# A change to a kernel

A Trainium2 kernel in Tile. Each change is traced through the code before it is run; then its result is given, and at the end why.

## The inputs

From the reference program:

~~~python
kernel_name = 'mk_adj_resnorm_d2_adj_512_6993a5'
def setup_inputs(seed: int = 0):
    np.random.seed(seed)
    _w = jnp.asarray
    def _rec_inputs():
        import jax
        import jax.numpy as jnp
        _gk = jax.random.key(seed)
        x = -0.000929 + 1 * jax.random.normal(jax.random.fold_in(_gk, 1), (64, 256, 512), jnp.float32)
        _a = jax.random.bernoulli(jax.random.fold_in(_gk, 2), 0.125, (256, 256))
        _a = jnp.logical_or(_a, jnp.swapaxes(_a, -1, -2))
        _a = jnp.logical_or(_a, jnp.eye(256, dtype=bool))
        adj = _a.astype(jnp.int32)
        return x, adj
    x, adj = _rec_inputs()
    def _L0_gnn_setup():
        import jax, jax.numpy as jnp
        import numpy as np
        B, K, DIN, DOUT = (32, 64, 512, 512)
        key = jax.random.key(seed)
        k1, k2, k3, k4 = jax.random.split(key, 4)
        x = jax.random.normal(k1, (B, K, DIN), dtype=jnp.float32)
        adj = jax.random.randint(k2, (K, K), 0, 2, dtype=jnp.int32)
        W = jax.random.normal(k3, (DOUT, 2 * DIN), dtype=jnp.float32) * 0.02
        b = jax.random.normal(k4, (DOUT,), dtype=jnp.float32) * 0.02
        return {'x': x, 'adj': adj, 'W': W, 'b': b}
    _L0_gnn_all = _L0_gnn_setup()
    _L0_gnn_in = {k: v for k, v in _L0_gnn_all.items() if k in ('W', 'b', )}
    del _L0_gnn_all
    def _L1_gnn_setup():
        import jax, jax.numpy as jnp
        import numpy as np
        D_MODEL = 512
        NUM_HEADS = 8
        D_HEAD = D_MODEL // NUM_HEADS
        B, N = (4, 2048)
        key = jax.random.key(seed)
        ks = jax.random.split(key, 10)
        s = 1.0 / np.sqrt(D_MODEL)
        inp = {'h': jax.random.normal(ks[0], (B, N, D_MODEL), dtype=jnp.float32), 'adj': jax.random.randint(ks[1], (N, N), 0, 2, dtype=jnp.int32), 'Wq': jax.random.uniform(ks[2], (D_MODEL, D_MODEL), jnp.float32, -s, s), 'bq': jax.random.uniform(ks[3], (D_MODEL,), jnp.float32, -s, s), 'Wk': jax.random.uniform(ks[4], (D_MODEL, D_MODEL), jnp.float32, -s, s), 'bk': jax.random.uniform(ks[5], (D_MODEL,), jnp.float32, -s, s), 'Wv': jax.random.uniform(ks[6], (D_MODEL, D_MODEL), jnp.float32, -s, s), 'bv': jax.random.uniform(ks[7], (D_MODEL,), jnp.float32, -s, s), 'Wo': jax.random.uniform(ks[8], (D_MODEL, D_MODEL), jnp.float32, -s, s), 'bo': jax.random.uniform(ks[9], (D_MODEL,), jnp.float32, -s, s)}
        return inp
    _L1_gnn_all = _L1_gnn_setup()
    _L1_gnn_in = {k: v for k, v in _L1_gnn_all.items() if k in ('Wq', 'bq', 'Wk', 'bk', 'Wv', 'bv', 'Wo', 'bo', )}
    del _L1_gnn_all
    return {
        "x": x,
        "adj": adj,
        "L0_gnn_W": _L0_gnn_in["W"],
        "L0_gnn_b": _L0_gnn_in["b"],
        "L1_gnn_Wq": _L1_gnn_in["Wq"],
        "L1_gnn_bq": _L1_gnn_in["bq"],
        "L1_gnn_Wk": _L1_gnn_in["Wk"],
        "L1_gnn_bk": _L1_gnn_in["bk"],
        "L1_gnn_Wv": _L1_gnn_in["Wv"],
        "L1_gnn_bv": _L1_gnn_in["bv"],
        "L1_gnn_Wo": _L1_gnn_in["Wo"],
        "L1_gnn_bo": _L1_gnn_in["bo"],
    }
~~~

## The kernel

This version passes the check below. Parts that the changes do not touch are left out, as marked.

~~~python
from contextlib import ExitStack
import concourse.bass as bass
import concourse.tile as tile
from concourse import mybir
from concourse.masks import make_identity
from concourse._compat import with_exitstack
F32 = mybir.dt.float32
F32R = mybir.dt.float32r
I32 = mybir.dt.int32
AF = mybir.ActivationFunctionType
ALU = mybir.AluOpType
AX = mybir.AxisListType
PSUM = bass.MemoryType.PSUM
P = 128
EPS = 1e-5
MASK = -3e38
LIMIT = 1e25
def load_weights(nc, pool, w, name):
    t = pool.tile([P, w.shape[0] // P, w.shape[1]], F32, tag=name, name=name)
    nc.scalar.dma_start(out=t, in_=w.rearrange("(c p) o -> p c o", p=P))
    return t
def transposed_graph(nc, a, aT, ident, pool, tag="tr"):
    NT = a.shape[1]
    for jc in range(NT):
        pt = pool.tile([P, 512], F32, tag=tag, name="pt_a")
        for it in range(NT):
            nc.tensor.transpose(pt[:, it * P:(it + 1) * P], a[:, it, jc * P:(jc + 1) * P], ident)
        nc.vector.tensor_copy(aT[:, jc, :], pt[:, :NT * P])
def layernorm(nc, small, mhalf, t):
    st = small.tile([P, 6], F32, tag="st", name="st")
    nc.vector.bn_stats(st, t)
    mv = small.tile([P, 2], F32, tag="mv", name="mv")
    nc.vector.bn_aggr(mv, st)
    ve = small.tile([P, 1], F32, tag="ve", name="ve")
    nc.vector.tensor_scalar(ve, mv[:, 1:2], EPS, None, ALU.add)
    rstd = small.tile([P, 1], F32, tag="rstd", name="rstd")
    nc.gpsimd.tensor_tensor(rstd, ve, mhalf, ALU.pow)
    nc.vector.tensor_scalar(t, t, mv[:, 0:1], rstd, ALU.subtract, ALU.mult)
def general_path(tc, x, adj, wiT, wjT, b0, wqT, bq, wkT, bk, wvT, bv, woT, bo, out):
    nc = tc.nc
    B, N, D = x.shape
    NT, NC, DH = N // P, D // P, 64
    with ExitStack() as ctx:
        const = ctx.enter_context(tc.tile_pool(name="g_const", bufs=1))
        work = ctx.enter_context(tc.tile_pool(name="g_work", bufs=1))
        small = ctx.enter_context(tc.tile_pool(name="g_small", bufs=2))
        psum = ctx.enter_context(tc.tile_pool(name="g_psum", bufs=2, space=PSUM))
        ident = const.tile([P, P], F32, name="g_ident")
        make_identity(nc, ident)
        mhalf = const.tile([P, 1], F32, name="g_mhalf")
# ... lines 51 to 55 left out
        for n, b in (("b0", b0), ("bv", bv), ("bo", bo)):
            bias[n] = const.tile([P, D], F32, name="g_" + n)
            nc.sync.dma_start(out=bias[n], in_=b.to_broadcast([P, D]))
        for n, b in (("bq", bq), ("bk", bk)):
            bias[n] = const.tile([P, NC], F32, name="g_" + n)
            nc.sync.dma_start(out=bias[n], in_=b)
        adj_i = const.tile([P, NT, N], I32, name="g_adj")
        nc.sync.dma_start(out=adj_i, in_=adj.rearrange("(t p) j -> p t j", p=P))
        a = const.tile([P, NT, N], F32, name="g_a")
        nc.vector.tensor_copy(a, adj_i)
        aT = const.tile([P, NT, N], F32, name="g_aT")
        transposed_graph(nc, a, aT, ident, psum)
        deg = const.tile([P, NT], F32, name="g_deg")
        nc.vector.tensor_reduce(deg, a, AX.X, ALU.add)
        maskb = const.tile([P, NT, N], F32, name="g_maskb")
        nc.vector.tensor_scalar(maskb, a, 0.0, MASK, ALU.is_equal, ALU.mult)
        with tc.For_i(0, B, 1) as i:
            xb = work.tile([P, NT, D], F32, tag="x", name="g_x")
            nc.sync.dma_start(out=xb, in_=x[bass.ds(i, 1)].rearrange("b (t p) d -> p (b t) d", p=P))
            xd = work.tile([P, NT, D], F32, tag="xd", name="g_xd")
            for t in range(NT):
                nc.vector.tensor_scalar(xd[:, t, :], xb[:, t, :], deg[:, t:t + 1], None, ALU.mult)
            def transposed(src, name):
                dst = work.tile([P, NC, N], F32, tag=name, name=name)
                for c in range(NC):
                    pt = psum.tile([P, 512], F32, tag="tr", name="g_pt")
                    for t in range(NT):
                        nc.tensor.transpose(pt[:, t * P:(t + 1) * P], src[:, t, c * P:(c + 1) * P], ident)
                    nc.scalar.copy(dst[:, c, :], pt[:, :N])
                return dst
            xdT = transposed(xd, "g_xdT")
            axT = work.tile([P, NC, N], F32, tag="axT", name="g_axT")
            for c in range(NC):
                pa = psum.tile([P, 512], F32, tag="mm", name="g_pa")
# ... lines 90 to 93 left out
            h = work.tile([P, NT, D], F32, tag="h", name="g_h")
            for t in range(NT):
                ts = slice(t * P, (t + 1) * P)
                po = psum.tile([P, 512], F32, tag="mm", name="g_po")
# ... lines 98 to 106 left out
            qT = work.tile([P, NC, N], F32, tag="qT", name="g_qT")
            kT = work.tile([P, NC, N], F32, tag="kT", name="g_kT")
            for dst, w, b in ((qT, wq_sb, bias["bq"]), (kT, wk_sb, bias["bk"])):
                for oc in range(NC):
                    pq = psum.tile([P, 512], F32, tag="mm", name="g_pq")
# ... lines 112 to 115 left out
            v = work.tile([P, NT, D], F32, tag="v", name="g_v")
            for t in range(NT):
                pv = psum.tile([P, 512], F32, tag="mm", name="g_pv")
# ... lines 119 to 122 left out
            aoT = work.tile([P, NC, N], F32, tag="aoT", name="g_aoT")
            for hd in range(2 * NC):
                pr, j = divmod(hd, 2)
                rows = slice(j * DH, (j + 1) * DH)
                ps = psum.tile([P, NT, N], F32, tag="sc", name="g_ps")
# ... lines 128 to 130 left out
                pe = work.tile([P, NT, N], F32, tag="pe", name="g_pe")
                nc.vector.scalar_tensor_tensor(pe, ps, 0.125, maskb, ALU.mult, ALU.add)
                nmax = small.tile([P, NT], F32, tag="nmax", name="g_nmax")
                nc.vector.tensor_reduce(nmax, pe, AX.X, ALU.max, negate=True)
                nc.vector.tensor_scalar(nmax, nmax, -MASK / 3, None, ALU.min)
                sums = small.tile([P, NT], F32, tag="sums", name="g_sums")
                for t in range(NT):
                    nc.scalar.activation(pe[:, t, :], pe[:, t, :], AF.Exp, bias=nmax[:, t:t + 1], scale=1.0,
                                         accum_out=sums[:, t:t + 1])
                rs = small.tile([P, NT], F32, tag="rs", name="g_rs")
                nc.vector.reciprocal(rs, sums)
                for t in range(NT):
                    nc.vector.tensor_scalar(pe[:, t, :], pe[:, t, :], rs[:, t:t + 1], None, ALU.mult)
                pT = work.tile([P, NT, N], F32, tag="pT", name="g_pT")
                for kc in range(NT):
                    pt = psum.tile([P, 512], F32, tag="tr", name="g_pt")
# ... lines 147 to 149 left out
                pav = psum.tile([P, 512], F32, tag="mm", name="g_pav")
# ... lines 151 to 154 left out
            for t in range(NT):
                po = psum.tile([P, 512], F32, tag="mm", name="g_po")
# ... lines 157 to 162 left out
                layernorm(nc, small, mhalf, o)
            nc.sync.dma_start(out=out[bass.ds(i, 1)].rearrange("b (t p) d -> p (b t) d", p=P), in_=h)
@with_exitstack
def gnn_then_attention_kernel(
# ... lines 167 to 182 left out
):
    nc = tc.nc
    keep = ctx.enter_context(tc.tile_pool(name="keep", bufs=1))
    flag = keep.tile([P, 1], I32, name="flag")
# ... lines 187 to 191 left out
def unshifted_path(ctx, tc, flag, x, adj, wiT, wjT, b0, wqT, bq, wkT, bk, wvT, bv, woT, bo, out):
    nc = tc.nc
    B, N, D = x.shape
    NT = N // P
    NC = D // P
    DH = 64
    R = 32
    NB = 2
    NG = B // NB
    H = D // 2
    SLOTS = NB * NC // 2
    QSCALE = 0.125
    RING = 7
    UP, DOWN, LIFT = 1 + 2.0 ** -12, 1 - 2.0 ** -13, 2.0 ** 12
    assert NT == 2 and NC == 4
    const = ctx.enter_context(tc.tile_pool(name="const", bufs=1))
    p1 = ctx.enter_context(tc.tile_pool(name="p1", bufs=1))
    p2 = ctx.enter_context(tc.tile_pool(name="p2", bufs=2))
    p3 = ctx.enter_context(tc.tile_pool(name="p3", bufs=3))
    p5 = ctx.enter_context(tc.tile_pool(name="p5", bufs=5))
    stream = ctx.enter_context(tc.tile_pool(name="stream", bufs=RING))
    small = ctx.enter_context(tc.tile_pool(name="small", bufs=3))
    brief = ctx.enter_context(tc.tile_pool(name="brief", bufs=2))
    dram = ctx.enter_context(tc.tile_pool(name="dram", bufs=1, space=bass.MemoryType.DRAM))
    ps_s = ctx.enter_context(tc.tile_pool(name="ps_s", bufs=2, space=PSUM))
    ps_v = ctx.enter_context(tc.tile_pool(name="ps_v", bufs=1, space=PSUM))
    ps_m = ctx.enter_context(tc.tile_pool(name="ps_m", bufs=3, space=PSUM))
    def bank(name):
        return ps_m.tile([P, 512], F32, tag="mm", name=name)
    def score_banks(name):
        return ps_s.tile([P, 2, 512], F32, tag="sc", name=name)
    def score_bank(name):
        return score_banks(name)[:, 0, :]
    def value_bank(name):
        return ps_v.tile([P, 512], F32, tag="av", name=name)
    def in_order(ins):
        tc.keep_in_program_order(ins)
    def anywhere(ins):
        pass
    def matmul(*args, **kw):
        in_order(nc.tensor.matmul(*args, **kw))
    def transpose(*args):
        in_order(nc.tensor.transpose(*args))
    xh = {}
    def load_x(b):
        if b < B:
            xh[b] = p5.tile([P, NT, D], F32, tag="xh", name="xh")
            in_order(nc.sync.dma_start(out=xh[b], in_=x[b].rearrange("(t p) d -> p t d", p=P)))
    b_bc = p1.tile([P, D], F32, tag="spread", name="b_bc")
    xB, hB = {}, {}
    def load_xB(b):
        if b < B:
            xB[b] = p1.tile([P, N // R, P], F32, tag="xB", name="xB")
            for q in range(D // P):
                in_order(nc.sync.dma_start(out=xB[b][q * R:(q + 1) * R],
                                           in_=x[b][:, q * P:(q + 1) * P].rearrange("(r a) n -> r a n", r=R)))
    load_xB(0)
    factors = []
    raw_j = [p1.tile([P, 2, D], F32, tag=t, name="raw") for t in ("xhead", "xlow")]
    raw_i = [p1.tile([P, 2, D], F32, tag=t, name="raw") for t in ("xdiff", f"wj{NC - 1}")]
    adj_i = p2.tile([P, NT, N], I32, tag="pe", name="adj_i")
    for w, raw in ((wjT, raw_j), (wiT, raw_i)):
        for h in range(2):
            in_order(nc.sync.dma_start(out=raw[h], in_=w.rearrange("(p h c) o -> p h c o", h=2, c=2)[:, h]))
    xT, xP, hP, qT, kT, vv, aoT, aoP = ({} for _ in range(8))
    ident = p1.tile([P, P], F32, tag="unused", name="ident")
    make_identity(nc, ident)
    mhalf = const.tile([P, 1], F32, name="mhalf")
    nc.gpsimd.memset(mhalf, -0.5)
    ones = const.tile([P, P], F32, name="ones")
    nc.gpsimd.memset(ones, 1.0)
    rtot = const.tile([P, B, NC // 2], F32, name="rtot")
    etot = const.tile([P, B, NC], F32, name="etot")
    graph = const.tile([P, NT, N], F32R, name="graph")
    maskT = const.tile([P, NT, N], F32, name="maskT")
    degb = const.tile([P, NT, D], F32, name="degb")
    a = p2.tile([P, NT, N], F32, tag="pe", name="a")
    aT = p2.tile([P, NT, N], F32, tag="pk", name="aT")
    deg = const.tile([P, NT], F32, tag="deg", name="deg")
    deg_up = const.tile([P, NT], F32, tag="deg_up", name="deg_up")
    def degrees():
        in_order(nc.vector.tensor_copy(a, adj_i))
        in_order(nc.vector.tensor_reduce(deg, a, AX.X, ALU.add))
        in_order(nc.vector.tensor_scalar(deg_up, deg, UP, None, ALU.mult))
    def turn_graph():
        both = score_banks("pt_a")
        for t in range(NT):
            for i in range(NT):
                transpose(both[:, t, i * P:(i + 1) * P], a[:, i, t * P:(t + 1) * P], ident)
        in_order(nc.scalar.copy(graph, both[:, :, :N]))
        in_order(nc.scalar.copy(aT, both[:, :, :N]))
    inexact = const.tile([P, 1], F32, name="inexact")
    def check_graph():
        exact = p2.tile([P, NT, N], F32, tag="hF", name="exact")
        in_order(nc.vector.tensor_tensor(exact, aT, graph.bitcast(F32), ALU.not_equal))
        in_order(nc.vector.tensor_reduce(inexact, exact.rearrange("p t n -> p (t n)"), AX.X, ALU.max))
        in_order(nc.vector.tensor_scalar(maskT, aT, 0.0, MASK, ALU.is_equal, ALU.mult))
    def degree_bias():
        for t in range(NT):
            in_order(nc.scalar.activation(degb[:, t, :], b_bc, AF.Identity, scale=deg[:, t:t + 1]))
    def add_bias(b):
        in_order(nc.gpsimd.tensor_tensor(xh[b], xh[b], degb, ALU.add))
    def load_bias(b, name):
        t = const.tile([P, NC], F32, tag=name, name=name)
        in_order(nc.sync.dma_start(out=t, in_=b))
        return t
    def channels(q):
        half, j = divmod(q, 2)
        return slice(j * DH + half * R, j * DH + (half + 1) * R)
    def chunk_sets(q, n=NC):
        if q < 2:
            return [(slice(0, n), slice(0, n))]
        return [(slice(i, n, 2), slice(1 - i, n, 2)) for i in range(2)]
    def load_wo(t, c0):
        w = woT.rearrange("(c p) o -> p c o", p=P)
        n = t.shape[1]
        for q in range(P // R):
            to = t[q * R:(q + 1) * R]
            if n == 1:
                in_order(nc.sync.dma_start(out=to, in_=w[channels(q), c0 ^ q // 2:(c0 ^ q // 2) + 1, :]))
            else:
                for i, j in chunk_sets(q, n):
                    in_order(nc.sync.dma_start(out=to[:, i], in_=w[channels(q), c0:c0 + n, :][:, j]))
    def small_loads():
        with nc.allow_non_contiguous_dma(reason="512 numbers, once"):
            for q in range(P // R):
                for i, j in chunk_sets(q):
                    in_order(nc.sync.dma_start(out=bv_t[q * R:(q + 1) * R, i],
                                               in_=bv.rearrange("r (c p) -> p (r c)", p=P)[channels(q), j]))
        in_order(nc.sync.dma_start(out=bo_bc, in_=bo.to_broadcast([P, D])))
        return load_bias(bq, "bq"), load_bias(bk, "bk")
    bv_t = const.tile([P, NC], F32, tag="bvt", name="bv_t")
    bo_bc = const.tile([P, D], F32, name="bo_bc")
    weights = {"wq": wqT, "wk": wkT, "wv": wvT, "wo": woT}
    kept = {name: dram.tile([NC, P, 3, D], F32, tag=name, name=name) for name in (*weights, "wi")}
    raws = {"wi": raw_i, "wj": raw_j}
    def load_raw(name, tiles):
        n = NC // len(tiles)
        for i, t in enumerate(tiles):
            if name == "wo":
                load_wo(t, n * i)
            else:
                w = weights[name].rearrange("(p c) o -> p c o", p=P)
                in_order(nc.sync.dma_start(out=t, in_=w[:, n * i:n * (i + 1), :]))
        raws[name] = tiles
    def raw_tile(tag):
        return [p1.tile([P, NC, D], F32, tag=tag, name="raw")]
    def pieces(name, j):
        n = NC // len(raws[name])
        if name in ("wq", "wk"):
            return [(slice(n * i, n * i + n), t[:, :, j * P:(j + 1) * P]) for i, t in enumerate(raws[name])]
        return [(slice(0, NC), raws[name][j // n][:, j % n, :].rearrange("p (c o) -> p c o", c=NC))]
    def spread_value_bias():
        spread = bias["wide"] = p1.tile([P, NC, P], F32, tag="spread", name="spread")
        in_order(nc.vector.tensor_copy(spread, bv_t.unsqueeze(2).to_broadcast([P, NC, P])))
    bias = {}
    queue = []
    coming = []
    started, lows = [], []
    def bring(several=1, left=1):
        for _ in range(several):
            if queue:
                name, j, first = queue.pop(0)
                f = stream.tile([P, 3, D], F32R, tag="factor", name="factor")
                coming.append(f)
                if first:
                    begin_make(f, name, j)
                    end_makes(left)
                else:
                    end_makes()
                    in_order(nc.scalar.dma_start(out=f.bitcast(F32), in_=kept[name][j]))
    def cut(f):
        return [f[:, i, :].rearrange("p (c o) -> p c o", c=NC) for i in range(3)]
    def begin_make(f, name, j):
        head, lift, diff = cut(f)
        low = lows.pop() if lows else p2.tile([P, NC, P], F32, tag="hF", name="low")
        for cs, raw in pieces(name, j):
            in_order(nc.scalar.activation(head[:, cs], raw, AF.Identity, scale=DOWN))
        for cs, raw in pieces(name, j):
            in_order(nc.gpsimd.tensor_tensor(low[:, cs], raw, head[:, cs].bitcast(F32), ALU.subtract))
        started.append((f, low, name, j))
    def end_makes(left=0):
        while len(started) > left:
            f, low, name, j = started.pop(0)
            head, lift, diff = cut(f)
            in_order(nc.scalar.activation(lift, low, AF.Identity, scale=LIFT))
            in_order(nc.vector.scalar_tensor_tensor(diff, low, LIFT, head.bitcast(F32), ALU.mult, ALU.subtract))
            if name != "wj":
                in_order(nc.sync.dma_start(out=kept[name][j], in_=f.bitcast(F32)))
    def make_first(name, j):
        f = p1.tile([P, 3, D], F32R, tag=f"wj{j if name == 'wj' else j % 2}", name="factor")
        if name == "wj":
            factors.append(f)
        begin_make(f, name, j)
        end_makes(1)
    def fold_value_bias():
        pb = bank("pb")
        for c in range(NC):
            matmul(pb, bias["wide"][:, c], raws["wo"][c][:, 0, :], start=(c == 0), stop=(c == NC - 1))
        in_order(nc.vector.tensor_add(bo_bc, pb, bo_bc))
    def norm_stats(t, order=anywhere):
        st = brief.tile([P, 6], F32, tag="st", name="st")
        order(nc.vector.bn_stats(st, t))
        mv = brief.tile([P, 2], F32, tag="mv", name="mv")
        order(nc.vector.bn_aggr(mv, st))
        ve = brief.tile([P, 1], F32, tag="ve", name="ve")
        order(nc.vector.tensor_scalar(ve, mv[:, 1:2], EPS, None, ALU.add))
        below = small.tile([P, 1], F32, tag="below", name="below")
        order(nc.vector.tensor_scalar(below, mv[:, 0:1], -1.0, None, ALU.mult))
        rstd = small.tile([P, 1], F32, tag="rstd", name="rstd")
        order(nc.gpsimd.tensor_tensor(rstd, ve, mhalf, ALU.pow))
        return below, rstd
    def norm_apply(t, below, rstd, order=anywhere):
        shift = small.tile([P, 1], F32, tag="shift", name="shift")
        order(nc.scalar.activation(shift, below, AF.Identity, scale=rstd))
        order(nc.scalar.activation(t, t, AF.Identity, bias=shift, scale=rstd))
    def norm(t, order=anywhere):
        norm_apply(t, *norm_stats(t, order), order)
    def transposed(dst, blocks):
        in_order(nc.vector.transpose(dst.rearrange("p c (n a) -> p a c n", n=R),
                                     blocks.rearrange("p a (r c) -> p a c r", c=NC)))
    def turn_x(b, tag="xT"):
        if b < B:
            xT[b] = p1.tile([P, NC, N], F32, tag=tag, name="xT")
            transposed(xT[b], xB.pop(b))
    def x_head(b):
        if b < B:
            xP[b] = [p1.tile([P, NC, N], F32R, tag="hA" if b % NB else "xhead", name="x_head"), None, None]
            split_head(xP[b], xT[b])
    def x_diff(b):
        if b < B:
            xP[b][2] = p1.tile([P, NC, N], F32R, tag="hD" if b % NB else "xdiff", name="x_diff")
            split_diff(xP[b], xT[b])
    def x_low(b):
        if b < B:
            xP[b][1] = p1.tile([P, NC, N], F32R, tag="hL" if b % NB else "xlow", name="x_low")
            split_low(xP[b], xT[b], nc.gpsimd)
    def x_least(b):
        if b < B:
            xP[b][2] = p1.tile([P, NC, N], F32R, tag="xdiff", name="x_diff")
            in_order(nc.scalar.activation(xP[b][2], xP[b][0].bitcast(F32), AF.Identity, scale=UP - 1))
    def x_less_low(b):
        if b < B:
            d = xP[b][2]
            in_order(nc.gpsimd.tensor_tensor(d, d.bitcast(F32), xP[b][1].bitcast(F32), ALU.subtract))
    class Layer0:
        def __init__(self, b, plain=False):
            self.b, self.plain, self.streamed = b, plain, None
            self.banks, self.stats, self.mj, self.hi, self.lo = {}, {}, {}, {}, {}
        def times(self, side, t, which=(0, 1, 2), kind="M"):
            raw, parts = (raw_j, factors) if side == "j" else (raw_i, self.streamed)
            if which[0] == 0:
                self.banks[side, t] = (bank("po"), None) if self.plain else pair(kind)
            X, Y = self.banks[side, t]
            if self.plain:
                for c in ((0, 1), (2,), (3,))[which[0]] if len(which) == 1 else range(NC):
                    matmul(X, xT[self.b][:, c, t * P:(t + 1) * P], raw[c // 2][:, c % 2, :], start=(c == 0),
                           stop=(c == NC - 1))
                return
            for n in which:
                for c in range(NC):
                    rows_of_product((X, Y), xP[self.b], t, parts[c], c, (n,))
        def graph_half(self, t, which=(0, 1, 2)):
            self.times("j", t, which)
        def take_x(self, t):
            m = self.mj[t] = p3.tile([P, D], F32, tag="mj", name="mj")
            in_order(nc.scalar.activation(m, self.banks["j", t][0], AF.Identity, scale=1.0 if self.plain else UP))
        def take_y(self, t):
            if not self.plain:
                in_order(nc.vector.tensor_add(self.mj[t], self.banks["j", t][1], self.mj[t]))
        def take(self, t):
            self.take_x(t)
            self.take_y(t)
        def cut_up(self, t):
            m = self.mj.pop(t)
            self.hi[t] = p2.tile([P, D], F32R, tag="hi", name="hi")
            self.lo[t] = p3.tile([P, D], F32R, tag="mj", name="lo")
            in_order(nc.scalar.copy(self.hi[t], m))
            in_order(nc.vector.tensor_tensor(self.lo[t], m, self.hi[t].bitcast(F32), ALU.subtract))
        def own_half(self, t, which=(0, 1, 2), kind="M"):
            self.times("i", t, which if len(which) == 1 else (0, 2, 1), kind)
            if len(which) > 1 or which[0] == 2:
                self.add_own(t)
        def add_own(self, t):
            r = xh[self.b][:, t, :]
            for src, d in zip(self.banks["i", t], (deg if self.plain else deg_up, deg)):
                if src is not None:
                    in_order(nc.vector.scalar_tensor_tensor(r, src, d[:, t:t + 1], r, ALU.mult, ALU.add))
        def neighbours(self):
            self.pa = score_banks("pa")
            for n, (part, j) in enumerate((part, j) for part in (self.hi, self.lo) for j in (1, 0)):
                for i in (1, 0):
                    matmul(self.pa[:, i, :], graph[:, j, i * P:(i + 1) * P], part[j],
                           start=(n == 0), stop=(n == 2 * NT - 1))
        def add(self, t):
            r = xh[self.b][:, t, :]
            in_order(nc.vector.tensor_add(r, self.pa[:, t, :], r))
        def stat(self, t):
            self.stats[t] = norm_stats(xh[self.b][:, t, :], in_order)
        def give(self, t):
            norm_apply(xh[self.b][:, t, :], *self.stats[t], in_order)
    def direct_steps(b):
        k = {}
        stats = {}
        def left(t, h):
            return xT[b][:, 2 * h:2 * h + 2, t * P:(t + 1) * P]
        def graph_half(h):
            if h == 0:
                k["mj"] = score_banks("po")
            for t in (1, 0):
                for c in range(2):
                    matmul(k["mj"][:, t, :], left(t, h)[:, c, :], raw_j[h][:, c, :],
                           start=(h == 0 and c == 0), stop=(h == 1 and c == 1))
        def own_half(t):
            k["mi", t] = bank("po")
            for h in range(2):
                for c in range(2):
                    matmul(k["mi", t], left(t, h)[:, c, :], raw_i[h][:, c, :], start=(h == 0 and c == 0),
                           stop=(h == 1 and c == 1))
        def halves(t):
            if t == 1:
                k["hi"] = {i: p2.tile([P, D], F32R, tag="hi", name="hi") for i in (1, 0)}
                k["lo"] = {i: p3.tile([P, D], F32R, tag="mj", name="lo") for i in (1, 0)}
            in_order(nc.scalar.copy(k["hi"][t], k["mj"][:, t, :]))
            in_order(nc.vector.tensor_tensor(k["lo"][t], k["mj"][:, t, :], k["hi"][t].bitcast(F32), ALU.subtract))
        def add_own(t):
            r = xh[b][:, t, :]
            in_order(nc.vector.scalar_tensor_tensor(r, k["mi", t], deg[:, t:t + 1], r, ALU.mult, ALU.add))
        def neighbours():
            k["pa"] = score_banks("pa")
            for n, (part, j) in enumerate((part, j) for part in ("hi", "lo") for j in (1, 0)):
                for i in (1, 0):
                    matmul(k["pa"][:, i, :], graph[:, j, i * P:(i + 1) * P], k[part][j],
                           start=(n == 0), stop=(n == 2 * NT - 1))
        def add(t):
            r = xh[b][:, t, :]
            in_order(nc.vector.tensor_add(r, k["pa"][:, t, :], r))
        def stat(t):
            stats[t] = norm_stats(xh[b][:, t, :], in_order)
        def give(t):
            norm_apply(xh[b][:, t, :], *stats[t], in_order)
        return graph_half, own_half, halves, add_own, neighbours, add, stat, give
    def three(tags):
        return [p1.tile([P, NC, NB * N], F32R, tag=t, name=t) for t in tags]
    def new_h(g):
        hP[g] = three(("hA", "hL", "hD"))
    def split_head(parts, src):
        in_order(nc.scalar.activation(parts[0], src, AF.Identity, scale=DOWN))
    def split_diff(parts, src):
        in_order(nc.vector.scalar_tensor_tensor(parts[2], parts[0].bitcast(F32), UP, src, ALU.mult, ALU.subtract))
    def split_low(parts, src, engine):
        in_order(engine.tensor_tensor(parts[1], src, parts[0].bitcast(F32), ALU.subtract))
    def split_three(parts, src, engine):
        split_head(parts, src)
        split_diff(parts, src)
        split_low(parts, src, engine)
    def cut_parts(parts, cs, cols):
        return [m if m is None else m[:, cs, cols] for m in parts]
    h_cols = {}
    def send_h(b, t):
        i = b % NB
        if t == 1:
            h_cols[b] = dram.tile([NT, D // P, P, P], F32, tag=f"h{i}", name="h_cols")
        in_order(nc.sync.dma_start(out=h_cols[b][t].rearrange("q p n -> p q n"),
                                   in_=xh[b][:, t, :].rearrange("p (q n) -> p q n", n=P)))
    def fetch_h(b, t):
        hB[b, t] = p1.tile([P, P // R, P], F32, tag=f"hB{t}", name="hB")
        in_order(nc.sync.dma_start(out=hB[b, t].rearrange("p a n -> p (a n)"),
                                   in_=h_cols[b][t].rearrange("q (r a) n -> (q r) (a n)", r=R)))
    def turn_h(b, t):
        g, i = divmod(b, NB)
        if i == 0 and t == 1:
            new_h(g)
        hF = p2.tile([P, NC, P], F32, tag="hF", name="hF")
        transposed(hF, hB.pop((b, t)))
        cols = slice(i * N + t * P, i * N + (t + 1) * P)
        return cut_parts(hP[g], slice(0, NC), cols), hF
    def h_transpose(b, t):
        g, i = divmod(b, NB)
        if i == 0 and t == 1:
            new_h(g)
        pt = bank("pt_h").rearrange("p (c n) -> p c n", c=NC)
        for c in range(NC):
            transpose(pt[:, c, :], xh[b][:, t, :].rearrange("p (n c) -> p c n", c=NC)[:, c, :], ident)
        cols = slice(i * N + t * P, i * N + (t + 1) * P)
        split_three(cut_parts(hP[g], slice(0, NC), cols), pt, nc.vector)
    def add_output_bias(b):
        in_order(nc.gpsimd.tensor_tensor(xh[b], xh[b], bo_bc.unsqueeze(1).to_broadcast([P, NT, D]), ALU.add))
    def pair(kind):
        if kind == "S":
            both = score_banks("pxy")
            return both[:, 0, :], both[:, 1, :]
        return bank("px"), value_bank("py") if kind == "A" else bank("py")
    def rows_of_product(banks, parts, t, f, c, which=(0, 1, 2)):
        X, Y = banks
        head, low, diff = (d[:, c, t * P:(t + 1) * P] for d in parts)
        first, end = c == 0, c == NC - 1
        for n in which:
            if n == 0:
                matmul(X, head, f[:, 0, :], start=first, stop=False, skip_group_check=True)
            elif n == 1:
                matmul(Y, diff, f[:, 2, :], start=first, stop=end, skip_group_check=True)
            else:
                matmul(X, low, f[:, 1, :], start=False, stop=end, skip_group_check=True)
    def cols_product(banks, parts, f):
        X, Y = banks
        head, low, diff = parts
        f = f.rearrange("p k (c o) -> p k c o", c=NC)
        for c in range(NC):
            matmul(X, f[:, 0, c, :], head[:, c, :], start=(c == 0), stop=False, skip_group_check=True)
        for c in range(NC):
            matmul(Y, f[:, 2, c, :], diff[:, c, :], start=(c == 0), stop=(c == NC - 1), skip_group_check=True)
        for c in range(NC):
            matmul(X, f[:, 1, c, :], low[:, c, :], start=False, stop=(c == NC - 1), skip_group_check=True)
    def qk_step(g, store, tag, bias, m, kind):
        def run():
            if m == 0:
                store[g] = p1.tile([P, NC, NB * N], F32, tag=tag, name=tag)
            X, Y = banks = pair(kind)
            cols_product(banks, hP[g], coming.pop(0))
            dst = store[g][:, m, :]
            in_order(nc.scalar.activation(dst, X, AF.Identity, bias=bias[:, m:m + 1], scale=UP))
            in_order(nc.vector.tensor_add(dst, Y, dst))
            bring()
        return run
    def v_evict(g, i, t, banks):
        X, Y = banks
        dst = vv[g][:, i, t, :]
        in_order(nc.scalar.activation(dst, X, AF.Identity, scale=UP))
        in_order(nc.vector.tensor_add(dst, Y, dst))
    def v_step(g, i, t, kind, last):
        def run():
            if g not in vv:
                vv[g] = p1.tile([P, NB, NT, D], F32, tag="v", name="v_sb")
            banks = pair(kind)
            for c in range(NC):
                rows_of_product(banks, hP[g], NT * i + t, coming[0 if last else c], c)
                if last:
                    coming.pop(0)
                    if c == 1:
                        bring(2, 9)
            v_evict(g, i, t, banks)
            if last:
                bring(2)
        return run
    def v_pair(g, i, kinds, last):
        def run():
            if g not in vv:
                vv[g] = p1.tile([P, NB, NT, D], F32, tag="v", name="v_sb")
            banks = {t: pair(kinds[t]) for t in (1, 0)}
            if last:
                for t in (1, 0):
                    for c in range(NC):
                        rows_of_product(banks[t], hP[g], NT * i + t, coming[0 if t == 0 else c], c)
                        if t == 0:
                            coming.pop(0)
                            bring()
                    v_evict(g, i, t, banks[t])
            else:
                for c in range(NC):
                    for t in (1, 0):
                        rows_of_product(banks[t], hP[g], NT * i + t, coming[c], c)
                for t in (1, 0):
                    v_evict(g, i, t, banks[t])
        return run
    def o_steps(g, early, turn):
        banks = {}
        r = {n: xh[NB * g + n // NT][:, n % NT, :] for n in range(NB * NT)}
        def times(n, cs, which):
            for c in cs:
                rows_of_product(banks[n], early if n < NT and c < 2 else aoP[g], n, coming[c], c, which)
        def add_x(n):
            in_order(nc.vector.scalar_tensor_tensor(r[n], banks[n][0], UP, r[n], ALU.mult, ALU.add))
        def add_y(n):
            in_order(nc.vector.tensor_add(r[n], banks[n][1], r[n]))
        def begin():
            banks[0] = pair("M")
            times(0, (0, 1), (0, 1, 2))
        def go_on():
            times(0, (2, 3), (0, 1))
        def own():
            banks[1] = pair("S")
            times(1, (0, 1), (0, 1, 2))
            times(0, (2, 3), (2,))
            times(1, (2, 3), (0, 1))
            times(1, (2, 3), (2,))
        def adds(n):
            add_x(n)
            add_y(n)
        def others():
            banks.update({2: pair("A"), 3: pair("S")})
            for c in range(NC):
                for which in ((0, 1), (2,)):
                    for n in (2, 3):
                        rows_of_product(banks[n], aoP[g], n, coming[0], c, which)
                coming.pop(0)
                if c:
                    bring()
                if c == 1:
                    bring()
                    h1 = turn(1)
                    split_head(*h1)
                    split_low(*h1, nc.gpsimd)
            add_x(2)
            split_diff(*h1)
            add_y(2)
            adds(3)
            split_three(*turn(0), nc.gpsimd)
        return begin, go_on, own, adds, others
    def finish_steps(g):
        rows = [(b, t) for b in (NB * g, NB * g + 1) for t in range(NT)]
        stats = {}
        def take(i):
            for b, t in rows[i:i + NT]:
                stats[b, t] = norm_stats(xh[b][:, t, :], in_order)
        def apply(i):
            for b, t in rows[i:i + NT]:
                norm_apply(xh[b][:, t, :], *stats[b, t], in_order)
            b = rows[i][0]
            in_order(nc.sync.dma_start(out=out[b].rearrange("(t p) d -> p t d", p=P), in_=xh[b]))
        return [lambda: take(0), lambda: apply(0), lambda: take(NT), lambda: apply(NT)]
    def scores(g, w):
        i, pr = divmod(w, NC)
        n0 = i * N
        ps = score_banks("ps").rearrange("p j (t q) -> p j t q", t=NT)
        for kc in range(NT):
            for j in range(2):
                rows = slice(j * DH, (j + 1) * DH)
                matmul(ps[:, j, kc, :], kT[g][rows, pr, n0 + kc * P:n0 + (kc + 1) * P],
                       qT[g][rows, pr, n0:n0 + N], start=True, stop=True)
        def exponentials(pair_up=True):
            pe = p2.tile([P, 2, NT, N], F32, tag="pe", name="pe")
            in_order(nc.vector.tensor_add(
                pe.rearrange("p j t q -> p j (t q)"), ps.rearrange("p j t q -> p j (t q)"),
                maskT.rearrange("p t q -> p (t q)").unsqueeze(1).to_broadcast([P, 2, NT * N])))
            flat = pe.rearrange("p j t q -> p (j t q)")
            in_order(nc.scalar.activation(flat, flat, AF.Exp, scale=QSCALE,
                                          accum_out=etot[:, NB * g + i, pr:pr + 1]))
            made[g, w] = pe, p2.tile([P, 2, N], F32, tag="pk", name="pk")
            if pair_up:
                add_pairs(g, w)
        return exponentials
    def add_pairs(g, w):
        pe, pk = made[g, w]
        in_order(nc.gpsimd.tensor_tensor(pk, pe[:, :, 0, :], pe[:, :, 1, :], ALU.add))
# ... lines 737 to 739 left out
    def target(g, w):
        i, pr = divmod(w, NC)
        return aoT[g][:, pr // 2 * 2:pr // 2 * 2 + 2, i * N:(i + 1) * N]
    def values(g, w):
        i, pr = divmod(w, NC)
        if w == 0:
            aoT[g] = p1.tile([P, NC, NB * N], F32, tag="aoT", name="aoT")
        pp = w % 2
        if pp == 0:
            pavs[g] = value_bank("pav").rearrange("p (r q) -> p r q", r=2)
        pe, _ = made[g, w]
        for kc in range(NT):
            for q in range(P // R):
                d0 = 2 * pr * DH + channels(q).start
                matmul(pavs[g][q * R:(q + 1) * R, pp ^ (q // 2), :], vv[g][:, i, kc, d0:d0 + R], pe[:, q % 2, kc, :],
                       start=(kc == 0), stop=(kc == NT - 1), tile_position=(0, q * R))
    def multiply():
        while products:
            d, spread = products.pop()
            in_order(nc.gpsimd.tensor_tensor(d, d, spread, ALU.mult))
    def divide_two(g, w, apart=False):
        dst = target(g, w)
        last = w == NB * NC - 1 and g < NG - 1
        in_order(nc.scalar.copy(dst, pavs[g]))
        i, pr = divmod(w, NC)
        end = divide(dst, [made.pop((g, w - 1))[1], made.pop((g, w))[1]],
                     rtot[:, NB * g + i, pr // 2:pr // 2 + 1], last, last or g == NG - 1 and w == 3)
        return end if apart else end()
    def total(rden, total_out):
        unused = p1.tile([P, N], F32, tag="unused", name="unused")
        in_order(nc.scalar.activation(unused, rden, AF.Identity, accum_out=total_out))
    def divide_at_once(g, w):
        den = score_bank("den").rearrange("p (r q) -> p r q", r=2)
        pks = [made.pop((g, w - 1 + pp))[1] for pp in range(2)]
        for s in range(2):
            for q in range(P // R):
                matmul(den[q * R:(q + 1) * R, s, :], ones[:, :R], pks[s ^ (q // 2)][:, q % 2, :], start=True,
                       stop=True, tile_position=(0, q * R))
        inverses = p1.tile([P, 2, N], F32, tag="spread", name="rden")
        for pp in range(2):
            in_order(nc.vector.reciprocal(inverses[:, pp, :], den[:, pp, :]))
            in_order(nc.vector.tensor_mul(target(g, w)[:, pp, :], pavs[g][:, pp, :], inverses[:, pp, :]))
        return inverses
    def end_values(inverses):
        unused = p2.tile([P, 2, N], F32, tag="hi", name="unused")
        in_order(nc.scalar.activation(unused, inverses, AF.Identity, accum_out=rtot[:, B - 1, NC // 2 - 1:NC // 2]))
    def ao_parts(g, i, cs):
        cols = slice(i * N, (i + 1) * N)
        return cut_parts(aoP[g], cs, cols), aoT[g][:, cs, cols]
    def cut_early(g):
        both = p1.tile([P, 2, 2, N], F32R, tag="xlow" if g else "hL", name="early")
        low = p1.tile([P, 2, N], F32R, tag="xdiff" if g else "hD", name="early")
        return [both[:, 0], low, both[:, 1]], aoT[g][:, 0:2, :N]
    def divide(dst, pks, total_out, last, other):
# ... lines 794 to 799 left out
        def end():
            spread = (p3 if other else p1).tile([P, 2, N], F32, tag="mj" if other else "spread", name="spread")
            rden = spread[:, 0, :]
            in_order(nc.vector.reciprocal(rden, den))
            for half in range(2):
                issuer = nc.scalar if last and half else nc.sync
                in_order(issuer.dma_start(out=spread[half * DH:(half + 1) * DH, 1, :],
                                          in_=spread[(1 - half) * DH:(2 - half) * DH, 0, :]))
            products.append((dst, spread))
            if last:
                return lambda: total(rden, total_out)
            total(rden, total_out)
        return end
    def run(steps):
        for s in steps:
            s()
    def product_order():
        return [("wv", c) for c in range(NC)] + [(n, m) for m in range(NC) for n in ("wq", "wk")]
# ... lines 818 to 822 left out
    def projection_steps(g, kinds="", paired=True):
        if paired:
            v = [v_pair(g, 0, "MS", False), v_pair(g, 1, "AS", True)]
        else:
            v = [v_step(g, i, t, kinds[NT * i + t], (i, t) == (NB - 1, 0)) for i in range(NB) for t in range(NT)]
        q, k = ([qk_step(g, store, tag, bias, m, kinds[m]) for m in range(NC)]
                for store, tag, bias, kinds in ((qT, "qT", bq_sb, "SSSM"), (kT, "kT", bk_sb, "MMMA")))
        return v, q, k
    warm = value_bank("warm")
    for _ in range(24):
        matmul(warm[:, :P], ones, ones, start=True, stop=True)
    in_order(nc.sync.dma_start(out=adj_i, in_=adj.rearrange("(t p) j -> p t j", p=P)))
    in_order(nc.sync.dma_start(out=b_bc, in_=b0.to_broadcast([P, D])))
    turn_x(0)
    load_x(0)
    load_xB(1)
    load_x(1)
    load_raw("wv", raw_tile("v"))
    load_xB(2)
    load_raw("wq", raw_tile("aoT"))
    load_raw("wk", [p5.tile([P, NT, D], F32, tag="xh", name="raw") for _ in range(2)])
    load_x(2)
    bq_sb, bk_sb = small_loads()
    mj0, mi0, halves0, own0, nb0, add0, stat0, give0 = direct_steps(0)
    mj1, mi1, halves1, own1, nb1, add1, stat1, give1 = direct_steps(1)
    spare_lows = p1.tile([P, NC, NC, P], F32, tag="qT", name="lows")
# ... lines 849 to 871 left out
    mj1(1)
    bring(3, 9)
    turn_x(2, "xT")
    load_xB(3)
    halves1(1)
    halves1(0)
    bring(1, 9)
    mi1(1)
    own1(1)
# ... lines 881 to 885 left out
    load_raw("wo", [p.tile([P, 1, D], F32, tag=t, name="raw") for p, t in ((p2, "hi"), (p3, "mj")) for _ in range(2)])
    end_makes()
    add_bias(2)
    v, q_, k = projection_steps(0, "SMSM", False)
    first, second = Layer0(2, True), Layer0(3, True)
    add1(1)
    stat1(1)
# ... lines 893 to 896 left out
    v[1]()
    first.own_half(1, (0,))
    v[0]()
    first.own_half(1, (1,))
    h_transpose(1, 1)
    h_transpose(1, 0)
    first.own_half(1, (2,))
    run(v[3:4])
    bring(3)
    end_makes()
    run(v[2:3])
    for m in range(NC):
        q_[m]()
        if m == 2:
            check_graph()
# ... lines 912 to 914 left out
    turn_x(3, "wj2")
    load_x(3)
    run([scores(0, 0), scores(0, 1), k[NC - 1]])
    for g in range(NG - 1):
        b1, b2, b3 = NB * (g + 1), NB * (g + 1) + 1, NB * (g + 2)
        every, upper, lower = slice(0, NC), slice(0, 2), slice(2, NC)
        if g == 0:
            fold_value_bias()
            add_bias(b2)
            first.graph_half(1)
            first.take(1)
            first.cut_up(1)
            make_first("wi", 0)
            first.graph_half(0)
            first.take(0)
            first.cut_up(0)
            make_first("wi", 1)
            first.own_half(0)
            end_makes()
        else:
            first.streamed = second.streamed = coming[1:1 + NC]
            k[NC - 1]()
            x_head(b2)
            x_low(b2)
            add_bias(b2)
            first.graph_half(0, (0, 2, 1))
            first.take(0)
            x_diff(b2)
            first.own_half(1, kind="S")
            first.own_half(0, kind="S")
            first.cut_up(0)
        values(g, 0)
        values(g, 1)
        divide_two(g, 1)
        run([scores(g, 2), scores(g, 3)])
        load_xB(b3)
        second.own_half(1)
        if g == 0:
            make_first("wi", 2)
        second.own_half(0)
        if g:
            for _ in range(NC):
                coming.pop(0)
                bring()
        values(g, 2)
        values(g, 3)
        multiply()
        if g == 0:
            make_first("wi", 3)
            end_makes()
        early = cut_early(g)
        split_head(*early)
        divide_two(g, 3)
        now, later = scores(g, 4), scores(g, 5)
        now()
        second.graph_half(1, (0, 2, 1))
        second.take_x(1)
        later()
        second.take_y(1)
        split_diff(*early)
        split_low(*early, nc.gpsimd)
        first.neighbours()
        second.graph_half(0, (0, 2, 1))
        second.cut_up(1)
        first.add(1)
        first.add(0)
        second.take(0)
        first.stat(1)
        second.cut_up(0)
        first.give(1)
        send_h(b1, 1)
        values(g, 4)
        values(g, 5)
        load_x(b3)
        multiply()
        if g == 0:
# ... lines 991 to 997 left out
        aoP[g] = three(("qT", "kT"))
        aoP[g].insert(1, None)
        split_head(*ao_parts(g, 0, lower))
        begin, go_on, own, adds, others = o_steps(g, early[0], lambda t: turn_h(b2, t))
        begin()
        later()
        second.neighbours()
        values(g, 6)
        invert()
# ... lines 1007 to 1009 left out
        send_h(b1, 0)
        second.add(0)
        aoP[g][1], = three(("v",))
        split_low(*ao_parts(g, 0, lower), nc.gpsimd)
        go_on()
        second.add(1)
        multiply()
        total_up = divide_two(g, 7)
        fetch_h(b1, 0)
        split_head(*ao_parts(g, 1, upper))
        second.stat(1)
        split_diff(*ao_parts(g, 1, upper))
        own()
        second.give(1)
        split_low(*ao_parts(g, 1, upper), nc.gpsimd)
        multiply()
# ... lines 1026 to 1028 left out
        split_head(*h11)
        second.stat(0)
        send_h(b2, 1)
        split_diff(*ao_parts(g, 1, lower))
        split_low(*ao_parts(g, 1, lower), nc.gpsimd)
        adds(1)
        second.give(0)
        h10 = turn_h(b1, 0)
        send_h(b2, 0)
# ... lines 1038 to 1044 left out
        fetch_h(b2, 0)
        first, second = Layer0(b3) if b3 < B else None, Layer0(b3 + 1)
        v, q_, k = projection_steps(g + 1)
        end = finish_steps(g)
        others()
        turn_x(b3)
        load_xB(b3 + 1)
        if g == 0:
            make_first("wj", 0)
            make_first("wj", 1)
        v[0]()
        if g == 0:
            make_first("wj", 2)
            make_first("wj", 3)
            end_makes()
        x_head(b3)
        x_low(b3)
        v[1]()
        x_diff(b3)
        run([end[0], q_[0], end[1], k[0], end[2], q_[1]])
        if first:
            first.graph_half(1, (0, 2, 1))
            first.take(1)
        run([end[3], k[1]])
        load_x(b3 + 1)
        add_output_bias(b1)
        if g + 2 < NG:
            add_bias(b3)
        run([q_[2]])
        add_output_bias(b2)
        if first:
            first.cut_up(1)
        run([k[2], q_[3]])
        turn_x(b3 + 1)
        run([scores(g + 1, 0), scores(g + 1, 1)])
        if g + 2 == NG:
            k[3]()
    g = NG - 1
    wo_sb = p1.tile([P, NC, D], F32, tag="hA", name="wo_sb")
    load_wo(wo_sb, 0)
    outs = {}
    def project(i, t, chunks):
        if chunks[0] == 0:
            outs[i, t] = bank("po")
        for c in chunks:
            matmul(outs[i, t], aoT[g][:, c, i * N + t * P:i * N + (t + 1) * P], wo_sb[:, c, :],
                   start=(c == 0), stop=(c == NC - 1))
    def finish(i, t):
        b = NB * g + i
        r = xh[b][:, t, :]
        nc.vector.tensor_add(r, outs[i, t], r)
        norm(r)
        nc.sync.dma_start(out=out[b].rearrange("(t p) d -> p t d", p=P)[:, t, :], in_=r)
    last = NB * NC - 1
    for w in range(last + 1):
# ... lines 1100 to 1117 left out
    rhi = const.tile([P, 1], F32, tag="rhi", name="rhi")
    nc.vector.tensor_reduce(rhi, rtot.rearrange("p b c -> p (b c)"), AX.X, ALU.add)
    ehi = const.tile([P, 1], F32, tag="ehi", name="ehi")
    nc.vector.tensor_reduce(ehi, etot.rearrange("p b c -> p (b c)"), AX.X, ALU.add)
    nc.vector.tensor_scalar(rhi, rhi, LIMIT, None, ALU.is_le)
    good = const.tile([P, 1], F32, tag="good", name="good")
    nc.vector.tensor_scalar(good, ehi, LIMIT, rhi, ALU.is_le, ALU.mult)
# ... lines 1125 to 1128 left out
def kernel(x, adj, L0_gnn_W, L0_gnn_b, L1_gnn_Wq, L1_gnn_bq, L1_gnn_Wk, L1_gnn_bk,
# ... lines 1130 to 1132 left out
    import concourse.tile as tile_
    from concourse.bass_utils import run_bass_kernel_spmd as run
    c = np.ascontiguousarray
    D = x.shape[-1]
    W = np.asarray(L0_gnn_W)
# ... lines 1138 to 1154 left out
    for name, a in ins.items():
        arrays[f"in_{name}_dram"] = a
        args.append(nc.dram_tensor(f"in_{name}_dram", a.shape, mybir.dt.from_np(a.dtype), kind="ExternalInput").ap())
    args.append(nc.dram_tensor("out_dram", x.shape, F32, kind="ExternalOutput").ap())
    with tile_.TileContext(nc) as tc:
        gnn_then_attention_kernel(tc, *args)
    r = run(nc, [arrays], core_ids=[0])
    return r.results[0]["out_dram"]
~~~

## The check

Each version is built for the chip and then run in the instruction-level simulator with its race detector on. The run must end, and the outputs must be finite and agree with the reference within bounds. A version can fail by a data race, a semaphore race, a deadlock, NaN or inf, wrong values, a read of memory that it has not written, or a refusal by the build. The simulator fills memory that was never written with NaN and refuses most reads of bytes that still belong to an earlier tile. Tile gives a tile its slot at its first write; tiles of one tag take their slots in the order in which the code first writes them, while other ready work may be reordered; a deadlock over slots is found when the kernel is built.

## Change 1, to the kernel above

~~~diff
--- before.py
+++ after.py
@@ -242,9 +242,8 @@
     def load_xB(b):
         if b < B:
             xB[b] = p1.tile([P, N // R, P], F32, tag="xB", name="xB")
-            for q in range(D // P):
-                in_order(nc.sync.dma_start(out=xB[b][q * R:(q + 1) * R],
-                                           in_=x[b][:, q * P:(q + 1) * P].rearrange("(r a) n -> r a n", r=R)))
+            in_order(nc.sync.dma_start(out=xB[b],
+                                       in_=x[b].rearrange("(r a) (q n) -> q r a n", r=R, n=P)))
     load_xB(0)
     factors = []
     raw_j = [p1.tile([P, 2, D], F32, tag=t, name="raw") for t in ("xhead", "xlow")]
@@ -348,7 +347,7 @@
     queue = []
     coming = []
     started, lows = [], []
-    def bring(several=1, left=1):
+    def bring(several=1, left=1, issuer=None):
         for _ in range(several):
             if queue:
                 name, j, first = queue.pop(0)
@@ -359,7 +358,7 @@
                     end_makes(left)
                 else:
                     end_makes()
-                    in_order(nc.scalar.dma_start(out=f.bitcast(F32), in_=kept[name][j]))
+                    in_order((issuer or nc.sync).dma_start(out=f.bitcast(F32), in_=kept[name][j]))
     def cut(f):
         return [f[:, i, :].rearrange("p (c o) -> p c o", c=NC) for i in range(3)]
     def begin_make(f, name, j):
@@ -686,9 +685,9 @@
                         rows_of_product(banks[n], aoP[g], n, coming[0], c, which)
                 coming.pop(0)
                 if c:
-                    bring()
+                    bring(issuer=nc.scalar)
                 if c == 1:
-                    bring()
+                    bring(issuer=nc.scalar)
                     h1 = turn(1)
                     split_head(*h1)
                     split_low(*h1, nc.gpsimd)
@@ -940,22 +939,23 @@
             first.graph_half(0, (0, 2, 1))
             first.take(0)
             x_diff(b2)
+            second.graph_half(1)
+            second.take_x(1)
             first.own_half(1, kind="S")
-            first.own_half(0, kind="S")
+            second.take_y(1)
             first.cut_up(0)
         values(g, 0)
         values(g, 1)
         divide_two(g, 1)
         run([scores(g, 2), scores(g, 3)])
         load_xB(b3)
-        second.own_half(1)
         if g == 0:
+            second.own_half(1)
             make_first("wi", 2)
-        second.own_half(0)
-        if g:
-            for _ in range(NC):
-                coming.pop(0)
-                bring()
+            second.own_half(0)
+        else:
+            first.own_half(0)
+            second.own_half(1)
         values(g, 2)
         values(g, 3)
         multiply()
@@ -967,10 +967,17 @@
         divide_two(g, 3)
         now, later = scores(g, 4), scores(g, 5)
         now()
-        second.graph_half(1, (0, 2, 1))
-        second.take_x(1)
+        if g == 0:
+            second.graph_half(1, (0, 2, 1))
+            second.take_x(1)
+        else:
+            second.own_half(0)
+            for _ in range(NC):
+                coming.pop(0)
+                bring()
         later()
-        second.take_y(1)
+        if g == 0:
+            second.take_y(1)
         split_diff(*early)
         split_low(*early, nc.gpsimd)
         first.neighbours()
~~~

### Trace

1. The hunks in order.
 - `load_xB`: four DMAs become one. It touches tag "xB" of p1 and the sync queue.
 - `bring` signature: a new `issuer` argument.
 - `bring` body: the reload of `kept` moves from `nc.scalar` to `(issuer or nc.sync)`. It touches stream ring slots, RING = 7.
 - `others`: both `bring` calls pass `issuer=nc.scalar`.
 - g > 0 head: `second.graph_half(1)` and `second.take_x(1)` come before `first.own_half(1, kind="S")`; `second.take_y(1)` follows it; then `first.cut_up(0)`. `first.own_half(0, kind="S")` goes away here. Touched: ps_m "mm" (3), ps_s "sc" (2), p3 "mj" (3), p2 "hi" (2).
 - Middle: for g > 0, `first.own_half(0)` (kind M) and `second.own_half(1)`.
 - Later: for g > 0, `second.own_half(0)` and the pop/bring loop sit after `now()`. The g = 0 path keeps its old order.

2. `load_xB` indices. With x[b] of [256, 512], R = 32 and P = 128, the source is [4, 32, 8, 128] with element strides 128, 4096, 512, 1. The destination is [128, 8, 128]. Both hold 131072 elements. Destination partition q*32 + r, row a, column n receives x[r*8 + a, q*128 + n]. The old form sent partition q*R + r, row a the same element, so the walk order agrees. Could differing ranks be refused? The printed lines show no other DMA with differing ranks, and the Trainium skill does not say what the builder asks of the two shapes. In "DMA: Bandwidth & Descriptors" the skill chooses the engine count from each side's slowest dimension separately, here 4 and 128, giving 4 engines. Destination partitions come from dim 0, as they must, here with a single row step. A small doubt remains about the builder's shape check.

3. `bring` on sync. The write `out=kept[name][j]` and the read `in_=kept[name][j]` are now sometimes on one queue, which does not by itself order them. In Tile the dependency on that DRAM tile becomes a semaphore wait, on whichever queue the read is issued. No unordered access comes from this.

4. Stream ring. The loop still pops `coming` NC = 4 times with a `bring()` after each pop, so each refill takes the slot of a factor whose readers are already written. The last readers of the streamed factors are `second.own_half(0)`, immediately before the loop. `first.streamed = second.streamed = coming[1:1 + NC]` is taken before `k[NC - 1]()` pops entry 0, so those four are still at the front when the loop pops. The O factors are next used in `begin()`, later. This count balances.

5. Inputs of the moved `second.graph_half(1)`. For g = 1: b1 = 4, b2 = 5, b3 = 6; `first` is batch 4 and `second` is batch 5. xP[5] gets head, low and diff from `x_head(b2)`, `x_low(b2)` and `x_diff(b2)`, all ahead of the matmuls, and `factors` was filled at g = 0. Nothing is read early.

6. PSUM at the head. `first.graph_half(0)` takes two "mm" banks, emptied by `first.take(0)`. `second.graph_half(1)` takes two; one is fresh, the other a bank already emptied. `take_x` and `take_y` read them. `first.own_half(1, kind="S")` uses a score pair between those reads and is emptied by `add_own`. Three banks suffice.

7. The "mj" ring of p3, three slots. Its writers are `m = self.mj[t] = p3.tile([P, D], F32, tag="mj", name="mj")` and `self.lo[t] = p3.tile([P, D], F32R, tag="mj", name="lo")`. `spread` joins only when `other` is true.
 - End of iteration 0: `first.take(1)` writes mj4[1]; `first.cut_up(1)` writes lo4[1], and mj4[1] is then free. Live: lo4[1].
 - Iteration 1: `first.take(0)` writes mj4[0]. Live: lo4[1], mj4[0].
 - `second.take_x(1)` writes mj5[1]. Live: lo4[1], mj4[0], mj5[1], which is all three slots.
 - `first.cut_up(0)` must now first-write lo4[0] with `nc.vector.tensor_tensor(self.lo[t], m, self.hi[t].bitcast(F32), ALU.subtract)`, where m is mj4[0].
Which of the three can be free by then?

8. Candidate mj4[0]. It is an input of the very instruction that needs the slot, so it cannot be released beforehand.

9. Candidate mj5[1]. Its last reader is `second.cut_up(1)`, whose lines stand after `first.neighbours()`. That method also writes lo5[1] of the same tag, which comes after lo4[0] in first-write order. Its vector instruction is in program order behind lo4[0]'s. No release from here.

10. Candidate lo4[1]. Its reader is `first.neighbours()`, with parts in the order (hi,1), (hi,0), (lo,1), (lo,0). The (lo,1) matmuls do not read lo4[0], so could they run first and free the slot? They are `in_order` on TensorE, behind `values(g, 2)`. That reads `pe` from the exponentials of `run([scores(g, 2), scores(g, 3)])`, whose `nc.vector.tensor_add(pe..., ps..., maskT...)` is `in_order` on VectorE behind the lo4[0] subtraction. The subtraction waits for lo4[1], lo4[1] for `neighbours`, `neighbours` for `values(g, 2)`, and that for VectorE past the subtraction. The cycle closes.

11. Compare the order before the change. `first.cut_up(0)` came while only lo4[1] and mj4[0] were live, so lo4[0] took the third slot. mj4[0] was then released, and mj5[1] took its place at `second.take_x(1)` after `now()`. Three slots were exactly enough; moving `take_x` ahead of `cut_up` raises the need to four. Could `spread` in "mj" alter this? In `divide_two`, `other` needs w = 7, or g = NG - 1 with w = 3; neither adds a free slot at this point.

12. Tag "hi" with two slots: hi4[1] and hi4[0] are live until `neighbours`, and hi5[1] follows it, as before. For g = 0 the changed branches keep the old order, so the first trip is not hurt. The overlap arises at g = 1 and repeats through g = 30 (NG = 32).

13. Remaining moved matmuls: `first.own_half(0)` and `second.own_half(1)` use kind M pairs, each emptied by its own `add_own`, before `values(g, 2)`. `second.own_half(0)` falls between `now()` and `later()` in "mm" banks, separate from the score banks. These raise no second fault.

14. Weighing. The only rival is the rank difference in `load_xB`, which would be a build refusal, but no rule supports it. The four-tile need in the three-slot "mj" tag does not depend on timing: first writes keep code order and the instructions are pinned. Part of `divide` is left out, but no line of it can release the three tiles named. The forecast is a slot deadlock, found when the kernel is built, at `first.cut_up(0)` of g = 1.

Verdict before the run: it deadlocks (chance of passing: 5 in 100).

### Result

The version deadlocked.

~~~text
DeadlockException: Deadlock detected!
Tile lo_1636 (needed by I-1638, InstTensorTensor from kernel.py::469) is waiting for a slot of tag 'mj' of pool 'p3' (bufs=3); all of that tag's slots are held by lo_1500, mj_1598, mj_1617.
Tile px_1707 (needed by I-1709, InstMatmult from kernel.py::232) is waiting for a slot of tag 'mm' of pool 'ps_m' (bufs=3); all of that tag's slots are held by den_1658, px_1691, py_1692.
If the tiles on a line above must be live at the same time, raise bufs= for their tag or give some of them another tag.
  line 1166, in kernel: with tile_.TileContext(nc) as tc:
~~~

## Trying a fix

Steps 7 to 10 found this fault: lo_1636 is lo4[0], and lo_1500, mj_1598 and mj_1617 are lo4[1], mj4[0] and mj5[1] in the three slots of 'mj'. px_1707's wait on 'mm' follows from it. The repair must write lo4[0] before mj5[1].

~~~diff
--- before.py
+++ after.py
@@ -941,8 +941,8 @@
             x_diff(b2)
             second.graph_half(1)
+            first.cut_up(0)
             second.take_x(1)
             first.own_half(1, kind="S")
             second.take_y(1)
-            first.cut_up(0)
         values(g, 0)
         values(g, 1)
~~~

With cut_up(0) first, lo4[0] takes the third 'mj' slot, mj4[0] is then free, and mj5[1] reuses its slot, so three suffice. The den and px/py banks of 'mm' are then drained by VectorE in program order. The two 'hi' slots carry the same tiles as before. Remaining risks are an ordering through the sync queue, where the reloads now stand, and the merged load_xB, which has been traced but not yet simulated. Chance of passing: 86 in 100.

The patched version passed the check.

The pass confirms that three "mj" slots suffice with `first.cut_up(0)` first; it was not run on a chip. The patch cures the fault for the check and keeps each hunk, giving up only the place of `cut_up(0)` behind `first.own_half(1, kind="S")`. "The repair must write lo4[0] before mj5[1]" is too strict: the message also names more `bufs` or another tag, which no run tried. The forecast's "where the reloads now stand" is too wide: `bring(issuer=nc.scalar)` keeps those in `others` off the sync queue. No run tested the `load_xB` or `issuer` lines alone.

## Why change 1 failed

The deciding rule comes from the message and the printed pools: a tile waits while all `bufs` slots of its tag are held. The wait becomes a deadlock because each holder's last reader is the waiting subtraction itself or stands behind it on in-order engines.

Before the change, `first.cut_up(0)` preceded `second.take_x(1)`. The `mj` of t = 0 was therefore released before batch 5's `mj` for t = 1 needed a slot.

On a chip. The build stops while the instructions are being ordered, so no program exists and nothing reaches a chip.

The trace in hindsight. The forecast of the trace was right, and steps 7 to 10 decided it.

Step 7's list of writers of "mj" is incomplete: `direct_steps` also writes its `lo` tiles there and `load_raw("wo", ...)` its raw tiles. Both are read for the last time before g = 1, so its count of live tiles stands. Step 10 is incomplete too: it puts the stop "behind `values(g, 2)`", a true dependency, but TensorE already stops earlier, at the message's second waiting tile. There `den` and one pair, likely that of the moved `first.own_half(0)` of step 13, fill all three "mm" banks.

Step 14's "no line of it can release the three tiles named" speaks of `divide`, which is partly left out; the message's holders bear it out.

The patched version keeps the single DMA of `load_xB` and the `issuer` lines. The doubt of step 2 is thus settled, and step 3 borne out, for the build and the simulator.

To carry over. When a producer is moved earlier past another user of the same pool tag, count the tiles of that tag live at each first write, and check whether each holder's last reader is the waiting instruction itself or cannot run until that instruction has run.
